# A change to a kernel

A Trainium2 kernel in raw Bass. Each change is traced through the code before it is run; then its result is given, and at the end why.

## The inputs

From the reference program:

~~~python
kernel_name = 'mk_macaron_d1_jaxref_r8_1b28fb'
~~~

The reference program's inputs, by name, type and shape:

~~~text
L0_attn_x: float32 [4, 512, 128]
L0_attn_in_proj_w: float32 [772, 128]
L0_attn_conv_w: float32 [512, 4]
L0_attn_conv_b: float32 [512]
L0_attn_dt_bias: float32 [4]
L0_attn_A_log: float32 [4]
L0_attn_D: float32 [4]
L0_attn_norm_w: float32 [256]
L0_attn_out_proj_w: float32 [128, 256]
L0_attn_ln_w: float32 [128]
L0_attn_ln_b: float32 [128]
L0_ffn_Wr: float32 [128, 8]
L0_ffn_br: float32 [8]
L0_ffn_W1: float32 [8, 128, 512]
L0_ffn_b1: float32 [8, 512]
L0_ffn_W2: float32 [8, 512, 128]
L0_ffn_b2: float32 [8, 128]
~~~

## The kernel

This version passes the check below. Parts that the changes do not touch are left out, as marked.

~~~python
import concourse.bass as bass
from concourse import mybir
from contextlib import ExitStack
F32 = mybir.dt.float32
F16 = mybir.dt.float16
BF16 = mybir.dt.bfloat16
I32 = mybir.dt.int32
U32 = mybir.dt.uint32
ALU = mybir.AluOpType
ACT = mybir.ActivationFunctionType
AX = mybir.AxisListType
ds = bass.ds
P = 128
BATCH, SEQ, D = 4, 512, 128
TOK = BATCH * SEQ
NT = TOK // P
NC = SEQ // P
# ... lines 18 to 27 left out
INNER, STATE, HEADS, HD, TAPS = 256, 128, 4, 64, 4
# ... lines 29 to 38 left out
Z0, DT0, X0 = 0, INNER, INNER + HEADS
WCOLS = 2 * INNER + 2 * STATE + HEADS
class Steps:
    def __init__(self, engine, sem):
        self.engine, self.sem, self.n = engine, sem, 0
# ... lines 44 to 67 left out
def row(tensor, t):
    return tensor[:, ds(t, 1), :].rearrange("p a c -> p (a c)")
def macaron_block(nc, x, in_proj_w, conv_w, conv_b, dt_bias, A_log, D_skip, norm_w, out_proj_w,
                  ln_w, ln_b, Wr, br, W1, b1, W2, b2, out):
    ctx = ExitStack()
    with ctx:
        def sb(name, shape, dt=F32):
            return ctx.enter_context(nc.sbuf_tensor(name, shape, dt))
        def sem(name):
            return ctx.enter_context(nc.semaphore(name))
        X = sb("X", [P, NT, D])
        XN = sb("XN", [P, NT, D])
        XNT = sb("XNT", [P, TOK])
# ... lines 81 to 87 left out
        in_rows_dt = sb("in_rows_dt", [HEADS, D])
        WT = sb("WT", [P, WCOLS])
        out_rows = sb("out_rows", [P, INNER])
        WoT = sb("WoT", [P, IC, D])
        cw = sb("cw", [P, TAPS, TAPS])
        cb = sb("cb", [P, TAPS])
        dtb = sb("dtb", [P, HEADS])
        alog = sb("alog", [P, HEADS])
        expA = sb("expA", [P, HEADS])
# ... lines 97 to 101 left out
        ident = sb("ident", [P, P])
        ones = sb("ones", [P, P])
        centre = sb("centre", [P, P])
        upto = sb("upto", [P, P])
        after = sb("after", [P, P])
# ... lines 107 to 168 left out
        dtr = sb("dtr", [P, NT, HEADS])
        sp = [sb(f"sp{k}", [P, NT, HEADS]) for k in range(5)]
        dt = sb("dt", [P, NT, HEADS])
        la = sb("la", [P, NT, HEADS])
        decay = sb("decay", [P, 3, NT, HEADS])
        dtd = sb("dtd", [P, NT, HEADS])
        acc = [XT_all[:, k * SEQ:(k + 1) * SEQ] for k in range(TAPS)]
        conv = [XT_all[:, (TAPS + k) * SEQ:(TAPS + k + 1) * SEQ] for k in range(TAPS)]
        gz = halves
# ... lines 178 to 181 left out
        seg_rhs = [sb(f"seg_rhs{u}", [P, HEADS, P]) for u in range(2)]
        eseg = [sb(f"eseg{u}", [P, HEADS, P]) for u in range(2)]
        mix = [sb(f"mix{u}", [P, HEADS, P]) for u in range(2)]
        spare = sb("spare", [P, 1])
        S = sb("S", [P, INNER])
# ... lines 187 to 193 left out
        PS = [ctx.enter_context(nc.psum_tensor(f"PS{i}", [P, 512], F32)) for i in range(8)]
        xn_dram = nc.dram_tensor("xn_rows", [TOK, D], F32, kind="Internal").ap()
        y_dram = nc.dram_tensor("y_rows", [SLOTS, D], F32, kind="Internal").ap()
        s_x = [sem(f"s_x{g}") for g in range(BATCH)]
        s_wr = sem("s_wr")
        s_par = sem("s_par")
        s_w = sem("s_w")
        s_const = sem("s_const")
        s_iota = sem("s_iota")
        s_prep = sem("s_prep")
        s_w1s = sem("s_w1s")
        s_pool = sem("s_pool")
# ... lines 206 to 212 stand in the diff
        s_var0 = sem("s_var0")
        s_root0 = sem("s_root0")
        s_root1 = sem("s_root1")
        s_root2 = sem("s_root2")
        s_root3 = sem("s_root3")
        s_var2 = sem("s_var2")
        s_var3 = sem("s_var3")
        s_nmu = sem("s_nmu")
        s_scaled = sem("s_scaled")
        s_added = sem("s_added")
        s_rs = sem("s_rs")
        s_xn = [sem("s_xn_dve"), sem("s_xn_act")]
        s_xnd = sem("s_xnd")
        s_lnT = sem("s_lnT")
        s_xnt = sem("s_xnt")
        s_small = sem("s_small")
# ... lines 229 to 254 left out
        s_yl = [sem(f"s_yl{g}") for g in range(BATCH)]
        s_gated = sem("s_gated")
        s_comb = sem("s_comb")
# ... lines 258 to 264 left out
        s_proj = sem("s_proj")
        s_tap = sem("s_tap")
        s_cv = sem("s_cv")
        s_silu = sem("s_silu")
# ... lines 269 to 282 left out
        s_kept = sem("s_kept")
        s_yt = sem("s_yt")
        s_yT = sem("s_yT")
        s_y2 = sem("s_y2")
        s_sq = sem("s_sq")
        s_sqs = sem("s_sqs")
        s_o = sem("s_o")
        s_oc = sem("s_oc")
        s_lnb = sem("s_lnb")
        block = ctx.enter_context(nc.Block())
        xf = x.rearrange("b s d -> (b s) d").rearrange("(t p) d -> p t d", p=P)
        of = out.rearrange("b s d -> (b s) d").rearrange("(t p) d -> p t d", p=P)
        N_CONST = 10
# ... lines 296 to 301 stand in the diff
        N_PARAMS = 13 + 2 * IC
        WR, PARAMS, WEIGHTS = 16 * 2, 16 * N_PARAMS, 16 * (1 + NE)
        def wait_xn(engine, g):
            if g in (1, 2):
                engine.wait_ge(s_xn[1], NT + g * NC)
            else:
                engine.wait_ge(s_xn[0], NC * (1 if g == 0 else 2))
        def load_outputs(engine, layer, groups):
            for u in range(YS_RING):
                engine.wait_ge(s_sc[u], 16 * ring_uses(u, YS_RING) * (layer + 1))
            rows = y_dram.rearrange("(p t k) d -> p t k d", t=NT, k=KTOP)
            for g in groups:
                tiles = slice(g * NC, (g + 1) * NC)
                engine.dma_start(Y[:, tiles, :, :].rearrange("p t k d -> p (t k d)"),
                                 rows[:, tiles, :, :].rearrange("p t k d -> p (t k d)")).then_inc(s_yl[g], 16)
        @block.sync
        def _(sp_):
            for g in range(BATCH):
                sp_.dma_start(X[:, g * NC:(g + 1) * NC, :], xf[:, g * NC:(g + 1) * NC, :]).then_inc(s_x[g], 16)
            params = [
# ... lines 322 to 324 left out
                (in_rows_dt[:], in_proj_w[INNER + CONV:INNER + CONV + HEADS, :]),
                (out_rows[:], out_proj_w),
                (cw[:], conv_w.rearrange("(c p) k -> p c k", p=P)),
                (vec_rows[NE * HC:NE * HC + TAPS, :], conv_b.rearrange("(c p) -> c p", p=P)),
                (vec_rows[NE * HC + TAPS:NE * HC + TAPS + IC, :], norm_w.rearrange("(c p) -> c p", p=P)),
                (vec_rows[NE * HC + TAPS + IC:VECS, :], b2),
# ... lines 331 to 344 left out
            for layer in range(2):
                sp_.wait_ge(s_te, layer + 1)
                sp_.wait_ge(s_w1s, 1)
                sp_.wait_ge(s_w, WEIGHTS)
                for j in range(SLOT_TILES):
                    w = j % TRIO
                    e = sp_.value_load(te_i[0:1, j:j + 1], min_val=0, max_val=NE - 1)
                    if layer * SLOT_TILES + j >= TRIO:
                        sp_.wait_ge(s_ytw, layer * SLOT_TILES + j - TRIO + 1)
                    sp_.dma_start(W2B[w][:], W2S[:, ds(e, 1), :].rearrange("p a d -> p (a d)")).then_inc(s_w2[w], 16)
                load_outputs(sp_, layer, range(BATCH))
            for g in range(BATCH):
                if g < BATCH - 1:
                    sp_.wait_ge(s_comb, 2 + g + 1)
                else:
# ... lines 360 to 365 stand in the diff
            return (decay[:, k, ds(q, 1), :].rearrange("p a h -> p (a h)").unsqueeze(2)
                    .broadcast_to([P, HEADS, HD]))
        @block.gpsimd
        def _(pool):
            g = nc.gpsimd
            st = Steps(pool, s_pool)
            st.done(g.memset(ones[:], 1.0))
            st.done(g.memset(ident[:], 0.0))
            st.done(g.memset(centre[:], -1.0 / D))
            st.settle()
            g.affine_select(out=ident[:], in_=ident[:], compare_op=ALU.not_equal, fill=1.0, base=0,
                            pattern=[[-1, P]], channel_multiplier=1).then_inc(s_const, 1)
            g.affine_select(out=centre[:], in_=centre[:], compare_op=ALU.not_equal, fill=1.0 - 1.0 / D, base=0,
# ... lines 379 to 392 left out
            small = dict(allow_small_or_imprecise_dtypes=True)
            g.iota(iota_e[:], pattern=[[1, NE]], base=0, channel_multiplier=0, **small).then_inc(s_const, 1)
            g.iota(iota_t[:], pattern=[[P, NT]], base=0, channel_multiplier=0, **small).then_inc(s_const, 1)
            g.iota(iota_st[:], pattern=[[1, SLOT_TILES]], base=0, channel_multiplier=0, **small).then_inc(s_const, 1)
            g.iota(iota_n[:], pattern=[[-1, P]], base=0, channel_multiplier=0, **small).then_inc(s_const, 1)
            g.iota(pair[:], pattern=[[1, KTOP], [KTOP, NT]], base=-MID_PAIR,
                   channel_multiplier=NG, **small).then_inc(s_const, 1)
            g.iota(iota_a[:], pattern=[[1, DENSE], [0, NG]], base=0, channel_multiplier=0, **small).then_inc(s_iota, 1)
            def experts(layer):
                pool.wait_ge(s_xnd, 16 * BATCH * (layer + 1))
# ... lines 403 to 416 left out
                                             ).then_inc(s_sc[u], 16)
            def add_output(k, g_, gated):
                xb = X[:, g_ * NC:(g_ + 1) * NC, :]
                pool.wait_ge(s_gated, gated)
                return g.tensor_tensor(xb, xb, (Y1, Y2)[k][:, g_ * NC:(g_ + 1) * NC, :], ALU.add)
            def root(out, square, least, lo, hi):
                st.link(g.tensor_scalar(rv[:, lo:hi], square, least, None, ALU.add))
                return g.tensor_tensor(out[:, lo:hi], rv[:, lo:hi], minus_half[:, lo:hi], ALU.pow)
            def root0(k):
                lo, hi = k * NC, (k + 1) * NC
                pool.wait_ge(s_var0, hi)
                root(rs, mv[:, lo:hi, 1], EPS, lo, hi).then_inc(s_root0, 1)
            def join_first():
# ... lines 430 to 435 stand in the diff
                pool.wait_ge(s_comb, 2)
                add_output(1, 3, 5).then_inc(s_comb_pool, 1)
                root0(2)
                root0(3)
            def join_last():
                st.link(add_output(0, 3, 6))
                add_output(1, 3, 7).then_inc(s_comb_pool, 1)
            def mixer():
                def segments(q, u):
                    if beyond(q, 2):
                        pool.wait_ge(s_seg, q - 1)
                    g.tensor_tensor(seg_rhs[u][:], upto[:].unsqueeze(1).broadcast_to([P, HEADS, P]),
                                    row(la, q).unsqueeze(2).broadcast_to([P, HEADS, P]), ALU.mult).then_inc(s_segr, 1)
                def mixing(q, u):
                    pool.wait_ge(s_gmm, q + 1)
                    pool.wait_ge(s_es, q + 1)
                    if beyond(q, 2):
                        pool.wait_ge(s_yp, q - 1)
                    g.tensor_tensor(mix[u][:], eseg[u][:], gm[u][:].unsqueeze(1).broadcast_to([P, HEADS, P]),
                                    ALU.mult).then_inc(s_mix, 1)
                def squares(q, u):
# ... lines 457 to 465 stand in the diff
                    lo, hi = FINAL[k]
                    pool.wait_ge(s_oc, hi)
                    root(rs1, O[:, lo:hi, D], INNER * EPS, lo, hi).then_inc(s_root1, 1)
                def root2(k):
                    lo, hi = FINAL[k]
                    pool.wait_ge(s_root1, k + 1)
                    pool.wait_ge(s_var2, hi)
                    root(rs2, mv2[:, lo:hi, 1], EPS, lo, hi).then_inc(s_root2, 1)
                def root3(k, ready):
                    lo, hi = FINAL[k]
                    pool.wait_ge(s_root2, k + 1)
                    pool.wait_ge(s_var3, ready)
# ... lines 478 to 482 left out
                def add_normed(k):
                    xb = X[:, k * NC:(k + 1) * NC, :]
                    pool.wait_ge(s_lnb, BATCH)
# ... lines 486 to 490 left out
                def batch(b, last_batch=False):
                    for c in range(NC):
                        q = b * NC + c
                        u = c % 2
                        if not (last_batch and c >= NC - 2):
                            segments(q + 2, u)
                        if beyond(q, 3):
                            squares(q - 3, 1 - u)
                        if (b, c) == (3, 0):
                            weigh(0)
                            add_normed(0)
                        mixing(q, u)
# ... lines 503 to 510 stand in the diff
                            root1(1)
                        elif (b, c) == (3, 1):
                            root2(1)
                            root3(0, 4)
                        elif (b, c) == (3, 2):
                            weigh(1)
                            add_normed(1)
                for b in range(BATCH):
                    batch(b, b == BATCH - 1)
                root1(2)
                squares(NT - 3, (NT - 3) % 2)
                root1(3)
# ... lines 523 to 526 left out
                root1(4)
                root2(3)
                root2(4)
                weigh(2)
                add_normed(2)
                root3(3, 10)
                root3(4, 12)
                root3(2, 16)
            experts(0)
            join_first()
            mixer()
            experts(1)
            join_last()
# ... lines 540 to 551 stand in the diff
                for t in range(g * NC, (g + 1) * NC):
                    last = mm(bank[:, t * width:(t + 1) * width], XNT[:, t * P:(t + 1) * P], rhs, start=True, stop=True)
                return last
            def logits(n, g):
                last = small(n, g, PS[LOGIT_BANK[g]], WrC[:], NE)
                if g:
                    last.then_inc(s_small, 1)
            def turn_last(k):
                lo, hi = FINAL[k]
                if k < BATCH - 1:
                    pe.wait_ge(s_added, k + 1)
                else:
                    pe.wait_ge(s_xf, hi - EARLIER)
                if k == 0:
                    pe.wait_ge(s_silu, BATCH * 6 - 1)
                for t in range(lo, hi):
                    last = nc.tensor.transpose(PS[TURN_BANK[k]][:, (t - lo) * P:(t - lo + 1) * P], X[:, t, :], ident[:])
                last.then_inc(s_lnT, 1)
            def logits_last(k):
                lo, hi = FINAL[k]
                pe.wait_ge(s_xnt, 2 * BATCH + TURN_AT[k])
                if k == 0:
                    pe.wait_ge(s_silu, BATCH * 6)
                elif k == 2:
                    pe.wait_ge(s_oc, NT)
                for t in range(lo, hi):
                    last = mm(PS[LAST_BANK[k]][:, t * NE:(t + 1) * NE], XNT[:, t * P:(t + 1) * P], WrC[:],
                              start=True, stop=True)
                if k != 3:
                    last.then_inc(s_small, 1)
            def first_logits():
                for g in range(BATCH):
                    pe.wait_ge(s_x[g], 16)
                    turn(0, g, X)
                    if g == 1:
                        pe.wait_ge(s_wr, WR)
                        pe.wait_ge(s_const, 2)
                        mm(PS[1][:, 0:NE], centre[:], WrS[:], start=True, stop=True).then_inc(s_wrm, 1)
                    if g == 2:
                        pe.wait_ge(s_wrc, 1)
                        logits(0, 0)
                        logits(0, 1)
                logits(0, 2)
                logits(0, 3)
            def last_logits():
                logits_last(1)
                keep_busy(14)
                turn_last(3)
                turn_last(4)
                logits_last(3)
                logits_last(4)
# ... lines 603 to 619 stand in the diff
                    nc.tensor.transpose(PS[6][:, c * P:(c + 1) * P], in_rows[:, c, :], ident[:])
                for c in range(2):
                    nc.tensor.transpose(PS[7][:, c * P:(c + 1) * P], in_rows[:, 4 + c, :], ident[:])
                nc.tensor.transpose(PS[7][:, 256:256 + HEADS], in_rows_dt[:], ident[0:HEADS, 0:HEADS])
                nc.tensor.transpose(PS[7][:, 260:260 + VECS], vec_rows[:], ident[0:VECS, 0:VECS])
                for c in range(IC):
                    last = nc.tensor.transpose(PS[5][:, c * P:(c + 1) * P], out_rows[:, c * P:(c + 1) * P], ident[:])
                last.then_inc(s_prep, 1)
            def experts(layer):
                pe.wait_ge(s_picks, layer + 1)
                mm(PS[4][:, 0:NE * NT], ones_bf[:], picks_bf[:], start=True, stop=True)
                mm(PS[3][:, 0:NE * NT], not_before_bf[:], picks_bf[:], start=True, stop=True).then_inc(s_cnt, 1)
                keep_busy(12)
                pe.wait_ge(s_w1s, 1)
                pe.wait_ge(s_oa, 2 * (layer + 1))
                for n, part in enumerate(PARTS):
                    pe.wait_ge(s_ob, 4 * layer + n + 1)
                    for q in range(part * QUARTER, (part + 1) * QUARTER):
                        last = mm(PS[5][:, 0:DENSE], onehot_b[:, q, :], onehot_a[:, :, q],
                                  start=(n == 0 and q % QUARTER == 0), stop=(n == 3 and q % QUARTER == QUARTER - 1))
                last.then_inc(s_idp, 1)
                keep_busy(14)
# ... lines 642 to 644 left out
                def arrive(g):
                    if G0 + g:
                        pe.wait_ge(s_xtc, G0 + g)
                    for k, i in enumerate(ARRIVALS[g]):
                        u = i % XG_RING
                        pe.wait_ge(s_gath[u], 16 * (layer * ring_uses(u, XG_RING) + i // XG_RING + 1))
                        last = nc.tensor.transpose(PS[0][:, k * P:(k + 1) * P],
                                                   XG[:, u, :], ident[:])
                    last.then_inc(s_xt, 1)
                def up(j):
# ... lines 655 to 661 left out
                    for half, ready in enumerate((s_upa, s_upb)):
                        for c in range(2):
                            h = 2 * half + c
                            last = mm(PS[2 + 2 * half + j % 2][:, c * P:(c + 1) * P], W1B[w][:, h * P:(h + 1) * P],
                                      XT_all[:, ds(start, P)], start=True, stop=True)
                        last.then_inc(ready, 1)
                def down(j):
# ... lines 669 to 674 left out
                    for c in range(HC):
                        last = mm(PS[1 + 6 * (j % 2)][:, 0:P], W2B[w][:, c * D:(c + 1) * D], H[w][:, c, :],
                                  start=(c == 0), stop=(c == HC - 1))
                    last.then_inc(s_y, 1)
                def leave(m):
# ... lines 680 to 682 left out
                    for k, i in enumerate(LEAVES[m]):
                        last = nc.tensor.transpose(PS[6][:, k * P:(k + 1) * P],
                                                   YT_all[:, i * P:(i + 1) * P], ident[:])
                    last.then_inc(s_yo, 1)
                for step in range(-2, SLOT_TILES):
                    if 0 <= step + 1 < SLOT_TILES:
                        up(step + 1)
                    for g in arrivals_at(step):
                        arrive(g)
                    if step < SLOT_TILES - 1:
                        for m in leaves_at(step):
                            leave(m)
                    if step >= 0:
                        down(step)
                for m in leaves_at(SLOT_TILES - 1) + leaves_at(SLOT_TILES):
                    leave(m)
            def mixer():
                def project(n, m):
# ... lines 701 to 712 stand in the diff
                    if beyond(q, 1):
                        pe.wait_ge(s_es, q)
                    mm(PS[5][:], after[:], seg_rhs[u][:].rearrange("p h t -> p (h t)"), start=True,
                       stop=True).then_inc(s_seg, 1)
                def batch(b, last_batch=False):
                    first = isinstance(b, int) and b == 0
                    def s1(c):
                        q = b * NC + c
                        tile = slice(c * P, (c + 1) * P)
                        if c == 0:
                            pe.wait_ge(s_silu, b * 6 + TAPS)
                        if c >= 2:
                            pe.wait_ge(s_xe, b * (NC - 1) + (c - 1))
                        elif not first:
# ... lines 727 to 730 left out
                        bank = PS[2 + c % 2]
                        for i in range(IC):
                            nc.tensor.transpose(bank[:, i * P:(i + 1) * P], conv[i][:, tile], ident[:])
                        mm(bank[:, INNER:INNER + P], conv[2][:, tile], conv[3][:, tile], start=True,
                           stop=True).then_inc(s_tr, 1)
                        if c < NC - 1:
                            if not (first and c == 0):
                                pe.wait_ge(s_bt, b * (NC - 1) + c)
                            if not first and c == 0:
                                pe.wait_ge(s_oc, q - 2)
                            if not first and c == 2:
                                pe.wait_ge(s_oc, q - 3)
                            nc.tensor.transpose(PS[4][:, 2 * P:3 * P], conv[2][:, tile], ident[:]).then_inc(s_trb, 1)
                    def s2(c):
# ... lines 745 to 751 stand in the diff
                               stop=False, skip_group_check=True)
                        pe.wait_ge(s_mix, q + 1)
                        pe.wait_ge(s_xd, q + 1)
                        for h in range(HEADS):
                            last = mm(PS[6][:, h * HD:(h + 1) * HD], mix[u][:, h, :], xdt[u][:, h * HD:(h + 1) * HD],
                                      start=False, stop=True, skip_group_check=True)
                        if c:
                            pe.wait_ge(s_S, b * (NC - 1) + c)
                            last = mm(PS[6][:, INNER:2 * INNER], conv[3][:, tile], S[:], start=True, stop=True,
                                      skip_group_check=True)
                        last.then_inc(s_yp, 1)
                        if c < NC - 1:
                            pe.wait_ge(s_bt, b * (NC - 1) + c + 1)
                            pe.wait_ge(s_xe, b * (NC - 1) + c + 1)
                            if not (first and c == 0):
# ... lines 767 to 769 left out
                            elif c == 0 and not first:
                                pe.wait_ge(s_y2, q)
                            mm(PS[7][:, INNER:2 * INNER], btok[u][:], xend[u][:], start=True, stop=True).then_inc(s_u, 1)
                    def s3(c):
                        q = b * NC + c
                        pe.wait_ge(s_yt, q + 1)
                        if not (first and c == 0):
                            pe.wait_ge(s_y2, q)
                        if c + 1 < NC - 1:
                            pe.wait_ge(s_S, b * (NC - 1) + (c + 2))
                        for i in range(IC):
                            last = nc.tensor.transpose(PS[7][:, i * P:(i + 1) * P], yt[c % 2][:, i * P:(i + 1) * P], ident[:])
                        last.then_inc(s_yT, 1)
                    if first:
                        pe.wait_ge(s_la, 1)
                        flat = la[:].rearrange("p t h -> p (t h)")
# ... lines 786 to 791 stand in the diff
                    if not last_batch:
                        project(b + 1, 0)
                    if first:
                        segments(1, 1)
                        pe.wait_ge(s_dece, 1)
                    for c in range(NC):
                        if c + 1 < NC:
                            s1(c + 1)
                        if c == NC - 1 and not last_batch:
                            segments(b * NC + c + 2, c % 2)
                        s2(c)
                        if not last_batch:
                            project(b + 1, c + 1)
                        elif c == 1:
                            turn_last(0)
                        elif c == 2:
# ... lines 808 to 811 left out
                            s3(c - 1)
                        if not (first and c < 2):
                            pe.wait_ge(s_bt, b * (NC - 1) + min(c + 2, NC - 1))
                            project_out(b * NC + c - 2, (c - 2) % NC)
                    if not last_batch:
                        project(b + 1, TAPS + 1)
                    s3(NC - 1)
                def project_out(q, c):
                    pe.wait_ge(s_y2, q + 1)
                    if beyond(q, 1):
                        pe.wait_ge(s_oc, q)
                    for i in range(IC):
                        mm(PS[4][:, 0:D], y2T[:, c, i, :], WoT[:, i, :], start=(i == 0), stop=(i == IC - 1))
# ... lines 825 to 832 stand in the diff
                project_out(NT - 2, NC - 2)
                project_out(NT - 1, NC - 1)
            pe.wait_ge(s_pool, 1)
            keep_busy(6)
            pe.wait_ge(s_const, 1)
            first_logits()
            pe.wait_ge(s_const, N_CONST)
            weights()
            experts(0)
            mixer()
            last_logits()
            experts(1)
        @block.scalar
        def _(act):
            A = nc.scalar.activation
            st = Steps(act, s_act)
            def apply(n, tiles):
                for t in tiles:
                    A(XN[:, t, :], X[:, t, :], ACT.Identity, bias=shift[:, t:t + 1],
                      scale=rs[:, t:t + 1]).then_inc(s_xn[1], 1)
            def store(n, g):
                act.wait_ge(s_xn[1], (n // 2) * (NT + 2 * NC) + (g + 1) * NC)
                act.dma_start(xn_dram.rearrange("(p t) d -> p t d", p=P)[:, g * NC:(g + 1) * NC, :],
# ... lines 856 to 862 stand in the diff
                    if g == 1:
                        act.wait_ge(s_wrm, 1)
                        A(WrC[:], PS[1][:, 0:NE], ACT.Copy).then_inc(s_wrc, 1)
                act.wait_ge(s_rs, 1)
                for g in range(BATCH):
                    apply(0, range(g * NC, (g + 1) * NC))
                    if g:
                        store(0, g - 1)
                store(0, BATCH - 1)
            def time_project(besides):
                act.wait_ge(s_xnd, 16 * BATCH)
                turned(1, 0)
                besides(0)
                besides(1)
# ... lines 877 to 881 left out
                besides(2)
                turned(1, 2)
                turned(1, 3)
            def turned_last(k):
                lo, hi = FINAL[k]
                act.wait_ge(s_lnT, 2 * BATCH + TURN_AT[k])
                A(XNT[:, lo * P:hi * P], PS[TURN_BANK[k]][:, 0:(hi - lo) * P], ACT.Copy).then_inc(s_xnt, 1)
            def normed(k):
                act.wait_ge(s_nmu, k + 1)
                for t in range(*FINAL[k]):
                    last = A(fin[:, t, :], res[:, t, :], ACT.Identity, bias=nmu[:, t:t + 1], scale=rs2[:, t:t + 1])
# ... lines 893 to 898 left out
            def last_logits():
# ... lines 900 to 911 left out
                store(2, BATCH - 1)
            def weights():
                act.wait_ge(s_prep, 1)
                act.wait_ge(s_par, PARAMS)
                st.done(A(WT[:, Z0:Z0 + INNER], PS[6][:, 0:INNER], ACT.Copy))
                st.done(A(WT[:, X0:X0 + INNER], PS[6][:, INNER:2 * INNER], ACT.Copy))
                st.done(A(WT[:, X0 + INNER:X0 + CONV], PS[7][:, 0:2 * P], ACT.Copy))
                st.done(A(WT[:, DT0:DT0 + HEADS], PS[7][:, 256:256 + HEADS], ACT.Copy))
                st.done(A(W1S[:, :, HID:W1W], PS[7][:, 260:260 + NE * HC].rearrange("p (e c) -> p e c", e=NE), ACT.Copy))
                st.done(A(cb[:], PS[7][:, 260 + NE * HC:260 + NE * HC + TAPS], ACT.Copy))
                st.done(A(nw[:], PS[7][:, 260 + NE * HC + TAPS:260 + NE * HC + TAPS + IC], ACT.Copy, scale=ROOT_INNER))
                st.done(A(W2S[:, :, HC * D:W2W], PS[7][:, 260 + NE * HC + TAPS + IC:260 + VECS].unsqueeze(2), ACT.Copy))
                st.done(A(expA[:], alog[:], ACT.Exp))
                st.settle()
                st.done(A(WoT[:, 0, :], PS[5][:, 0:P], ACT.Copy, scale=nw[:, 0:1]))
                st.settle()
                A(WoT[:, 1, :], PS[5][:, P:2 * P], ACT.Copy, scale=nw[:, 1:2]).then_inc(s_w1s, 1)
            def experts(layer):
                act.wait_ge(s_gd, layer + 1)
                A(ge[:], gd[:], ACT.Exp).then_inc(s_ge, 1)
                act.wait_ge(s_bf, layer + 1)
                for part in (k for k in PARTS if k):
                    own = slice(part * QUARTER, (part + 1) * QUARTER)
                    A(b_wide[:, own, :], b_f[:, own].unsqueeze(2).broadcast_to([P, QUARTER, P]),
                      ACT.Copy).then_inc(s_wide, 1)
# ... lines 937 to 940 left out
                def weights_of(j):
# ... lines 942 to 947 left out
                    A(W1B[w][:], W1S[:, ds(e, 1), :].rearrange("p a h -> p (a h)"), ACT.Copy).then_inc(s_w1, 1)
                def relu(j):
# ... lines 950 to 954 left out
                    for c in range(2):
                        last = A(H[w][:, 2 + c, :], PS[4 + j % 2][:, c * P:(c + 1) * P], ACT.Relu,
                                 bias=W1B[w][:, HID + 2 + c:HID + 3 + c])
                    last.then_inc(s_rb, 1)
                def copy_out(m):
# ... lines 960 to 966 left out
                    A(YS[:, u:u + n, :].rearrange("p t d -> p (t d)"), PS[6][:, 0:n * P],
                      ACT.Copy).then_inc(s_ysc, 1)
# ... lines 969 to 976 left out
                        for m in leaves_at(step):
                            copy_out(m)
                for m in leaves_at(SLOT_TILES - 1) + leaves_at(SLOT_TILES):
                    copy_out(m)
            def gated(layer, g, k):
                act.wait_ge(s_yl[g], 16 * (layer + 1))
                Yk = (Y1, Y2)[k]
                for t in range(g * NC, (g + 1) * NC):
                    last = A(Yk[:, t, :], Yk[:, t, :], ACT.Copy, scale=gate[:, k, t:t + 1])
                    if t < (g + 1) * NC - 1:
                        st.done(last)
                last.then_inc(s_gated, 1)
            def mixer():
                def tap(n, m):
                    k = BLOCKS[m]
                    act.wait_ge(s_proj, n * 6 + (m + 1))
                    if beyond(n, 1):
                        act.wait_ge(s_silu, n * 6 - 6 + (m + 1))
                    A(acc[m][:], PS[m % 2][:], ACT.Identity, bias=cb[:, k:k + 1],
                      scale=cw[:, k, TAPS - 1:TAPS]).then_inc(s_tap, 1)
                def silu(n, m):
                    if m < TAPS:
                        act.wait_ge(s_cv, n * TAPS + (m + 1))
                        if beyond(n, 1):
                            act.wait_ge(s_yp, n * NC)
# ... lines 1002 to 1008 stand in the diff
                        act.wait_ge(s_mix, q - 1)
                    A(eseg[u][:].rearrange("p h t -> p (h t)"), PS[5][:], ACT.Exp).then_inc(s_es, 1)
                def copy_out(q):
                    act.wait_ge(s_o, q + 1)
                    A(row(O, q), PS[4][:, 0:D + 1], ACT.Copy).then_inc(s_oc, 1)
                def load_table(function):
                    A(spare[:], ones[:, 0:1], function).then_inc(s_table, 1)
                def batch(b, last_batch=False):
                    first = isinstance(b, int) and b == 0
                    def copy_b(c):
                        act.wait_ge(s_trb, b * (NC - 1) + (c + 1))
                        if c >= 2:
                            act.wait_ge(s_u, b * (NC - 1) + (c - 1))
                        elif not first:
                            act.wait_ge(s_u, b * (NC - 1))
                        A(btok[c % 2][:], PS[4][:, 2 * P:3 * P], ACT.Copy).then_inc(s_bt, 1)
                    def squares(c):
                        q = b * NC + c
                        act.wait_ge(s_y2, q + 1)
                        if not (first and c < 2):
                            act.wait_ge(s_o, q - 1)
                        A(sq[c % 2][:], y2T[:, c, :, :], ACT.Square).then_inc(s_sq, 1)
                    copy_b(0)
                    if first:
                        act.wait_ge(s_dec, 1)
                        A(decay[:].rearrange("p k t h -> p (k t h)"), PS[3][:, 0:3 * NT * HEADS],
# ... lines 1035 to 1037 left out
                    for c in range(NC):
                        if c + 1 < NC - 1:
                            copy_b(c + 1)
                        if not last_batch:
                            tap(b + 1, c)
                            if c == 0 and not first:
# ... lines 1044 to 1046 left out
                        elif (b, c) == (3, 1):
# ... lines 1048 to 1050 left out
                        if c == NC - 1:
                            if not last_batch:
                                load_table(ACT.Silu)
                                for m in range(TAPS):
# ... lines 1055 to 1057 left out
                        if not (first and c < 2):
# ... lines 1059 to 1061 left out
                    if not last_batch:
                        silu(b + 1, TAPS)
                    squares(NC - 2)
                    if not last_batch:
                        silu(b + 1, TAPS + 1)
# ... lines 1067 to 1069 left out
                A(sp[1][:], sp[0][:], ACT.Exp, scale=-1.0).then_inc(s_spe, 1)
                tap(0, 3)
                for m in range(TAPS + 2):
                    silu(0, m)
                load_table(ACT.Exp)
                for b in range(BATCH):
                    batch(b, b == BATCH - 1)
# ... lines 1077 to 1095 left out
        def _(dve):
# ... lines 1097 to 1099 left out
            def rsqrt(r, val, tmp, besides=None):
                k = 0
                def link(instruction):
                    nonlocal k
                    st.done(instruction)
                    if besides:
                        besides(k)
# ... lines 1107 to 1117 left out
            def scales(lo, hi, besides=None):
# ... lines 1119 to 1123 left out
                rsqrt(rs[:, lo:hi], rv[:, lo:hi], rt[:, lo:hi], besides)
            def input_statistics(k):
                if k:
                    dve.wait_ge(s_comb_pool, k)
                else:
                    dve.wait_ge(s_comb, 1)
# ... lines 1130 to 1134 left out
            def norm(k):
                dve.wait_ge(s_root0, k + 1)
                dve.wait_ge(s_xnd, 16 * BATCH)
# ... lines 1138 to 1143 left out
            def parameters():
                dve.wait_ge(s_par, PARAMS)
                dve.wait_ge(s_w1s, 1)
                for c in range(IC):
                    st.done(v.tensor_scalar(diagD[:, c, :], ident[:], Dch[:, c:c + 1], None, ALU.mult))
                st.settle()
            def logits(ready, bank, lo, hi):
                dve.wait_ge(s_small, ready)
                st.link(v.tensor_tensor(lg[:, lo:hi, :],
                                        PS[bank][:, lo * NE:hi * NE].rearrange("p (t e) -> p t e", e=NE),
# ... lines 1154 to 1165 left out
            def route(layer):
# ... lines 1167 to 1176 left out
                st.link(v.tensor_tensor_scan(run[:].rearrange("p e t -> p (e t)"), ones[:, 0:NE * NT],
# ... lines 1178 to 1215 left out
                st.link(v.tensor_tensor_scan(end_e[:], ones[:, 0:NE], tiles_e[:], 0.0, ALU.mult, ALU.add))
# ... lines 1217 to 1230 left out
            def experts(layer):
# ... lines 1232 to 1249 left out
                def add_bias(j):
# ... lines 1251 to 1255 left out
                    v.tensor_scalar(YT_all[:, ds(start, P)], PS[1 + 6 * (j % 2)][:, 0:P], W2B[w][:, HC * D:W2W], None,
# ... lines 1257 to 1264 left out
            def combine(layer, g):
# ... lines 1266 to 1269 left out
                last.then_inc(s_comb, 1)
# ... lines 1271 to 1273 left out
            def first_choice(layer, g):
                dve.wait_ge(s_yl[g], 16 * (layer + 1))
                for t in range(g * NC, (g + 1) * NC):
                    side.done(add_choice(0, Y1, t))
            def time_steps(besides, meanwhile):
                def link(instruction):
                    st.done(instruction)
                    besides()
                    st.settle()
                dve.wait_ge(s_small, 4)
                st.link(v.tensor_tensor(dtr[:], PS[2][:, 0:NT * HEADS].rearrange("p (t h) -> p t h", h=HEADS),
                                        dtb[:].unsqueeze(1).broadcast_to([P, NT, HEADS]), ALU.add))
# ... lines 1286 to 1300 left out
                st.link(v.tensor_tensor(la[:], dt[:], expA[:].unsqueeze(1).broadcast_to([P, NT, HEADS]), ALU.mult))
# ... lines 1302 to 1327 left out
            def add_normed(k):
                side.settle()
                dve.wait_ge(s_root2, k + 1)
                dve.wait_ge(s_lnb, BATCH)
# ... lines 1332 to 1334 left out
            def outer_statistics(k):
                if k < BATCH - 1:
# ... lines 1337 to 1347 left out
            def choose(ready, bank, lo, hi):
                logits(ready, bank, lo, hi)
# ... lines 1350 to 1375 left out
            def mixer():
                def by_head(tensor, q):
                    return row(tensor, q).unsqueeze(2).broadcast_to([P, HEADS, HD])
                def tap(n, m, j):
                    back = TAPS - 1 - j
                    if j == 0:
                        dve.wait_ge(s_tap, n * TAPS + (m + 1))
                    else:
                        side.settle()
                    last = v.scalar_tensor_tensor(out=acc[m][:, back:SEQ], in0=PS[m % 2][:, 0:SEQ - back],
                                                  scalar=cw[:, BLOCKS[m], j:j + 1], in1=acc[m][:, back:SEQ],
                                                  op0=ALU.mult, op1=ALU.add)
                    if j < TAPS - 2:
# ... lines 1389 to 1391 left out
                def taps(n, m):
                    for j in range(TAPS - 1):
                        tap(n, m, j)
                def batch(b, last_batch=False):
                    first = isinstance(b, int) and b == 0
                    def d1(c):
# ... lines 1398 to 1400 left out
                        if not (first and c < 2):
                            dve.wait_ge(s_mix, q - 1)
                        v.tensor_tensor(gm[u][:], PS[2 + u][:, INNER:INNER + P], upto[:], ALU.mult).then_inc(s_gmm, 1)
                        if not (first and c < 2):
# ... lines 1405 to 1407 left out
                        if c < NC - 1:
                            if c >= 2:
                                dve.wait_ge(s_u, b * (NC - 1) + (c - 1))
                            elif not first:
# ... lines 1412 to 1414 left out
                    def d2(c, between):
# ... lines 1416 to 1430 left out
                        if not (first and c < 2):
# ... lines 1432 to 1438 left out
                    def d3(c):
                        q = b * NC + c
                        dve.wait_ge(s_yT, q + 1)
                        if c == 0:
                            dve.wait_ge(s_silu, (b + 1) * 6)
                        if not first:
                            dve.wait_ge(s_o, q - NC + 1)
                        v.tensor_tensor(y2T[:, c, :, :], PS[7][:, 0:INNER].rearrange("p (i t) -> p i t", i=IC),
                                        gz[:, :, ds(q, 1), :].rearrange("p i a t -> p i (a t)"), ALU.mult).then_inc(s_y2, 1)
                    d1(0)
                    for c in range(NC):
# ... lines 1450 to 1455 left out
                        elif (b, c) == (3, 1):
# ... lines 1457 to 1462 left out
                        elif (b, c) == (2, 0):
                            inner_statistics(0)
                        elif (b, c) == (2, 1):
                            negative_mean(0)
                        elif (b, c) == (3, 0):
                            outer_statistics(0)
                        elif (b, c) == (3, 1):
                            shifts(0)
                        elif (b, c) == (3, 2):
# ... lines 1472 to 1482 left out
                rest = [(2, j) for j in range(TAPS - 1)]
                time_steps(lambda: tap(0, *rest.pop(0)) if rest else None, lambda: taps(0, 3))
                assert not rest
                for b in range(BATCH):
                    batch(b, b == BATCH - 1)
# ... lines 1488 to 1491 left out
            for t in range(NT):
                on_arrival(t)
            scales(0, NT)
            minus_mean(0, NT)
            dve.wait_ge(s_wr, WR)
            dve.wait_ge(s_const, N_CONST)
            for part, (lo, hi) in enumerate(((0, 2 * NC), (2 * NC, EARLIER), (EARLIER, NT))):
                logits(part + 1, 2 - part, lo, hi)
                for t in range(lo, hi):
                    best(t)
                which(lo, hi)
            route(0)
# ... lines 1504 to 1511 stand in the diff
            dve.sem_inc(s_comb, 1)
            norm(0)
            input_statistics(1)
            input_statistics(2)
            input_shift(1)
            input_statistics(3)
            mixer()
            finish()
            route(1)
            experts(1)
            for g in range(BATCH - 1):
                combine(1, g)
_INS = ["L0_attn_x", "L0_attn_in_proj_w", "L0_attn_conv_w", "L0_attn_conv_b", "L0_attn_dt_bias", "L0_attn_A_log",
        "L0_attn_D", "L0_attn_norm_w", "L0_attn_out_proj_w", "L0_attn_ln_w", "L0_attn_ln_b", "L0_ffn_Wr", "L0_ffn_br",
        "L0_ffn_W1", "L0_ffn_b1", "L0_ffn_W2", "L0_ffn_b2"]
def kernel(**inputs):
# ... lines 1528 to 1537 left out
    out = nc.dram_tensor("out_x", (BATCH, SEQ, D), F32, kind="ExternalOutput").ap()
# ... lines 1539 to 1541 left out
~~~

## The check

Each version is built for the chip and then run in the instruction-level simulator with its race detector on. The run must end, and the outputs must be finite and agree with the reference within bounds. A version can fail by a data race, a semaphore race, a deadlock, NaN or inf, wrong values, a read of memory that it has not written, or a refusal by the build. The simulator fills memory that was never written with NaN and refuses most reads of bytes that still belong to an earlier tile.

## Change 1, to the kernel above

~~~diff
--- before.py
+++ after.py
@@ -206,7 +206,6 @@
         s_side = sem("s_side")
         s_dve = sem("s_dve")
         s_act = sem("s_act")
-        s_near = sem("s_near")
         s_xf = sem("s_xf")
         s_wrm = sem("s_wrm")
         s_wrc = sem("s_wrc")
@@ -296,6 +295,7 @@
         QUARTER = NG // 4
         PARTS = (1, 2, 0, 3)
         LOGIT_BANK = (2, 2, 1, 0)
+        NORM_BANK = ((3, 4, 5, 6), (3, 4, 5, 3))
         TURN_BANK = (0, 5, 6, 7, 3)
         LAST_BANK = (1, 2, 4, 0, 0)
         EARLIER = NT - NC
@@ -360,6 +360,8 @@
                     sp_.wait_ge(s_comb_pool, 4)
                 sp_.dma_start(of[:, g * NC:(g + 1) * NC, :], X[:, g * NC:(g + 1) * NC, :]).then_inc(s_out, 16)
             sp_.wait_ge(s_out, 16 * BATCH)
+        def project_bank(n, m):
+            return PS[2 + m] if n == 0 and m >= TAPS else PS[m % 2]
         def heads(ap):
             return ap.rearrange("p (h d) -> p h d", h=HEADS)
         def by_chunk(k, q):
@@ -430,6 +432,7 @@
                 st.link(add_output(0, 1, 1))
                 add_output(1, 1, 2).then_inc(s_comb_pool, 1)
                 root0(0)
+                wait_xn(pool, 0)
                 st.link(add_output(0, 2, 3))
                 add_output(1, 2, 4).then_inc(s_comb_pool, 1)
                 root0(1)
@@ -457,9 +460,9 @@
                     pool.wait_ge(s_sq, q + 1)
                     g.tensor_tensor(sq[u][:, 0, :], sq[u][:, 0, :], sq[u][:, 1, :], ALU.add).then_inc(s_sqs, 1)
                 pool.wait_ge(s_par, PARAMS)
-                for k in (2, 3):
-                    wait_xn(pool, k)
-                for k in range(BATCH):
+                def add_bias_ahead(k):
+                    for n in (2, 3):
+                        wait_xn(pool, n)
                     xb = X[:, k * NC:(k + 1) * NC, :]
                     g.tensor_tensor(xb, xb, lnb[:].unsqueeze(1).broadcast_to([P, NC, D]), ALU.add).then_inc(s_lnb, 1)
                 def root1(k):
@@ -503,8 +506,13 @@
                         if 0 < c < NC - 1:
                             pool.wait_ge(s_S, b * (NC - 1) + c)
                             g.tensor_tensor(heads(S_kept[:]), heads(S[:]), by_chunk(2, q), ALU.mult).then_inc(s_kept, 1)
-                        if (b, c) == (1, 3):
+                        if (b, c) == (0, 3):
+                            add_bias_ahead(0)
+                            add_bias_ahead(1)
+                        elif (b, c) == (1, 3):
                             root1(0)
+                            add_bias_ahead(2)
+                            add_bias_ahead(3)
                         elif (b, c) == (2, 2):
                             root2(0)
                         elif (b, c) == (2, 3):
@@ -540,12 +548,12 @@
         @block.tensor
         def _(pe):
             mm = nc.tensor.matmul
-            def keep_busy(n):
+            def keep_busy(n, bank=0):
                 for _ in range(n):
-                    mm(PS[0][:, 0:P], ones[:], ones[:], start=True, stop=True)
+                    mm(PS[bank][:, 0:P], ones[:], ones[:], start=True, stop=True)
             def turn(n, g, source):
                 for c in range(NC):
-                    last = nc.tensor.transpose(PS[3 + g][:, c * P:(c + 1) * P], source[:, g * NC + c, :], ident[:])
+                    last = nc.tensor.transpose(PS[NORM_BANK[n][g]][:, c * P:(c + 1) * P], source[:, g * NC + c, :], ident[:])
                 last.then_inc(s_lnT, 1)
             def small(n, g, bank, rhs, width):
                 pe.wait_ge(s_xnt, BATCH * n + g + 1)
@@ -603,17 +611,25 @@
                 turn_last(2)
                 logits_last(2)
             def time_project(besides):
-                pe.wait_ge(s_near, 1)
-                keep_busy(12)
+                pe.wait_ge(s_yl[0], 16)
+                keep_busy(26)
                 for k in range(BATCH):
                     wait_xn(pe, k)
                     turn(1, k, XN)
+                    if k < 2:
+                        keep_busy(2, 5)
                     if k == 0:
                         besides(0)
-                    last = small(1, k, PS[2], WT[:, DT0:DT0 + HEADS], HEADS)
-                    if k < 2:
-                        besides(k + 1)
-                last.then_inc(s_small, 1)
+                    if k != 2:
+                        small(1, k, PS[2], WT[:, DT0:DT0 + HEADS], HEADS)
+                    if k == 0:
+                        for m in (1, 4, 5):
+                            besides(m)
+                    elif k == 1:
+                        besides(2)
+                small(1, 2, PS[2], WT[:, DT0:DT0 + HEADS], HEADS).then_inc(s_small, 1)
+                besides(3)
+                keep_busy(16, 4)
             def weights():
                 pe.wait_ge(s_par, PARAMS)
                 for c in range(4):
@@ -701,12 +717,12 @@
                     k = BLOCKS[m]
                     if m == 0 and not beyond(n, 1):
                         pe.wait_ge(s_xnt, BATCH + 1)
-                    if m >= 2:
+                    if 2 <= m and (n or m < TAPS):
                         pe.wait_ge(s_cv, n * TAPS + (m - 1))
                     elif beyond(n, 1):
                         pe.wait_ge(s_silu, n * 6 - 1 + m)
                     w0 = X0 + k * P if k < TAPS else Z0 + (k - TAPS) * P
-                    mm(PS[m % 2][:], WT[:, w0:w0 + P], XNT[:, ds(n * SEQ, SEQ)], start=True,
+                    mm(project_bank(n, m)[:], WT[:, w0:w0 + P], XNT[:, ds(n * SEQ, SEQ)], start=True,
                        stop=True).then_inc(s_proj, 1)
                 def segments(q, u):
                     pe.wait_ge(s_segr, q + 1)
@@ -745,7 +761,9 @@
                         q = b * NC + c
                         tile = slice(c * P, (c + 1) * P)
                         u = c % 2
-                        if not (first and c == 0):
+                        if first and c == 0:
+                            pe.wait_ge(s_silu, 6)
+                        else:
                             pe.wait_ge(s_yt, q)
                         for i in range(IC):
                             mm(PS[6][:, i * P:(i + 1) * P], conv[i][:, tile], diagD[:, i, :], start=(i == 0),
@@ -786,6 +804,7 @@
                         for k, m in enumerate((upto, after, ones)):
                             last = mm(PS[3][:, k * NT * HEADS:(k + 1) * NT * HEADS], m[:], flat, start=True, stop=True)
                         last.then_inc(s_dec, 1)
+                        keep_busy(8, 4)
                     s1(0)
                     if first:
                         segments(0, 0)
@@ -825,8 +844,6 @@
                     pe.wait_ge(s_sqs, q + 1)
                     mm(PS[4][:, D:D + 1], sq[c % 2][:, 0, :], ones[:, 0:1], start=True, stop=True).then_inc(s_o, 1)
                 time_project(lambda m: project(0, m))
-                for m in range(3, TAPS + 2):
-                    project(0, m)
                 for b in range(BATCH):
                     batch(b, b == BATCH - 1)
                 turn_last(1)
@@ -856,7 +873,7 @@
                               XN[:, g * NC:(g + 1) * NC, :]).then_inc(s_xnd, 16)
             def turned(n, g):
                 act.wait_ge(s_lnT, BATCH * n + g + 1)
-                A(XNT[:, g * SEQ:(g + 1) * SEQ], PS[3 + g][:], ACT.Copy).then_inc(s_xnt, 1)
+                A(XNT[:, g * SEQ:(g + 1) * SEQ], PS[NORM_BANK[n][g]][:], ACT.Copy).then_inc(s_xnt, 1)
             def first_logits():
                 for g in range(BATCH):
                     turned(0, g)
@@ -1002,7 +1019,8 @@
                         A(conv[BLOCKS[m]][:], acc[m][:], ACT.Silu).then_inc(s_silu, 1)
                     else:
                         act.wait_ge(s_proj, n * 6 + (m + 1))
-                        A(gz[:, m - TAPS, ds(n * NC, NC), :].rearrange("p c t -> p (c t)"), PS[m % 2][:], ACT.Silu).then_inc(s_silu, 1)
+                        A(gz[:, m - TAPS, ds(n * NC, NC), :].rearrange("p c t -> p (c t)"), project_bank(n, m)[:],
+                          ACT.Silu).then_inc(s_silu, 1)
                 def decays(q, u):
                     act.wait_ge(s_seg, q + 1)
                     if beyond(q, 2):
@@ -1504,8 +1522,6 @@
             experts(0)
             parameters()
             combine(0, 0)
-            dve.wait_ge(s_comb, 1)
-            dve.sem_inc(s_near, 1)
             input_statistics(0)
             first_choice(0, 3)
             side.settle()
~~~

### Trace

1. Hunks in order:
   - `s_near` is removed.
   - `NORM_BANK` is added, with (3,4,5,6) for n=0 and (3,4,5,3) for n=1.
   - `project_bank` sends n=0, m=4 and 5 to PS[6] and PS[7].
   - `join_first` gains `wait_xn(pool, 0)`.
   - The lnb additions to X move from the mixer start to (0,3) and (1,3).
   - `keep_busy` gains a bank, and `turn` takes `NORM_BANK`.
   - PE `time_project` waits on s_yl[0] and changes the order of `small` and `besides`.
   - `project` loses the s_cv wait for n=0, m≥4, and takes `project_bank`.
   - PE `s2` waits on s_silu≥6 first, and `keep_busy(8, 4)` follows s_dec.
   - The loop of `project(0, m)` for m=3..5 is removed.
   - ACT `turned` and `silu` take the new banks.
   - DVE drops its s_near increment and the wait before it.

2. What replaces s_near? PE now waits `pe.wait_ge(s_yl[0], 16)`. `load_outputs` issues that DMA only after every `s_sc[u]` has reached its layer count. The scatters follow ACT's copies out of PS[6], whose guards are partly left out. PE's 26 matmuls into PS[0] come after its own expert work. PS[0]'s arrival readers fed the expert tiles that were scattered, so they have finished.

3. s_near also stood after DVE `parameters()`, which writes diagD. PE reads diagD in `s2`. `wait_xn(pe, 0)` needs s_xn[0]≥4, which comes from DVE `norm(0)`. That follows `parameters()` and its `st.settle()`, so diagD stays ordered.

4. Does turn(1,3) overwrite PS[3] while turned(1,0) still reads it? PE ran `small(1, 0, ...)` first, whose wait is `s_xnt, BATCH * n + g + 1` = 5, and turned(1,0) gives that fifth increment. Closed. turn(1,2) writes PS[5] after the two `keep_busy(2, 5)` calls, on the same engine, where matmuls complete in program order. `keep_busy(16, 4)` and `keep_busy(8, 4)` write PS[4] after `small(1, 1)` waited for s_xnt≥6, so turned(1,1) has read it.

5. Trace of the new PE order and s_proj:
   - k=0: turn 0, keep_busy, `besides(0)` makes s_proj 1. small(1,0) follows. Then `for m in (1, 4, 5)` makes s_proj 2, 3 and 4.
   - k=1: turn 1, keep_busy, small(1,1), then `besides(2)` makes s_proj 5.
   - k=2: turn 2 only.
   - k=3: turn 3, small(1,3).
   - After the loop: small(1,2) with s_small, then `besides(3)` makes s_proj 6.
   The issue order is 0,1,4,5,2,3. Before, it was 0,1,2,3,4,5.

6. Do the consumers still count by that order? ACT `tap` waits `act.wait_ge(s_proj, n * 6 + (m + 1))` and the diff leaves it alone. tap(0,0) needs 1 and tap(0,1) needs 2, both correct. tap(0,2) needs 3, which is now the completion of project(0,4) into PS[6]. tap(0,2) reads `PS[m % 2]` = PS[0], which project(0,2) writes as the fifth increment.

7. Could something else hold tap(0,2) back until project(0,2) is done? ACT's lines between `besides(1)` and `besides(2)` are partly left out, so that case is not settled alone. PE reaches `besides(2)` only after small(1,1), which waits for s_xnt≥6, that is ACT's turned(1,1). It also waits `s_cv` ≥ 1, DVE's finished tap 0. Both can come long after s_proj reads 4, so the printed wait gives no order.

8. tap(0,3) is a second case. On ACT it follows turned(1,3) and the `sp[1]` Exp, and waits for s_proj≥4. project(0,5) already gave 4 in k=0. PE issues project(0,3) into PS[1] last, after small(1,3), which waits for s_xnt≥8 (turned(1,3)), and after small(1,2). DVE's step-time work starts after `dve.wait_ge(s_small, 4)`, and small(1,2) gives that increment just before `besides(3)`. Even if the Exp waits for that work, it is ordered after small(1,2) and not after project(0,3). So ACT's read of PS[1] and PE's write have no semaphore between them.

9. Does DVE repair it? Its `tap` waits `s_tap, n * TAPS + (m + 1)` and then reads `PS[m % 2]` directly. s_tap only says that ACT's unguarded tap ran. DVE's reads of PS[0] for m=2 and PS[1] for m=3 are therefore just as unordered with PE's writes. The PSUM page of the Trainium skill says that two engines on one bank and quadrant at once raise a collision, and that reads then return wrong data.

10. Does it hang instead? project(0,2) needs s_cv≥1 and project(0,3) needs s_cv≥2. Those come from taps 0 and 1, whose projections are issued in k=0. silu(0,4) and silu(0,5) wait for s_proj≥5 and 6, and both counts are reached. No cycle appears.

11. `s2(0)` writes PS[6] after `pe.wait_ge(s_silu, 6)`, so silu(0,4) has read PS[6] and silu(0,5) has read PS[7]. That closes the new banks on the reader side.

12. `wait_xn(pool, 0)` needs DVE norm(0), which waits for s_root0≥1. Pool gave it one line earlier with `root0(0)`, and s_xnd comes from layer 0. No cycle shows. `add_bias_ahead` waits for XN groups 2 and 3; counts s_xn[1]≥NT+8 and s_xn[0]≥8 also cover groups 1 and 0, so all norm reads of X have ended. Later users wait for s_lnb≥BATCH, reached after (1,3).

13. Weighing: the new banks and the moved X additions have ordering lines. The projection order does not match the thresholds in ACT's `tap`. s_proj has one producer in program order, so the fault is an unordered PSUM access and not ambiguous increments. The tap(0,3) case rests on printed lines, and tap(0,2) likely meets it earlier. Values would be wrong as well, but the race detector should meet the unordered PS[0] or PS[1] read first. The forecast is a data race.

Verdict before the run: it fails with a data race (chance of passing: 5 in 100).

### Result

The version failed with a data race.

~~~text
PsumBankConflict: PSUM bank conflict (core 0): Activation READ(PS0) and the earlier PE WRITE(PS0) both use PSUM bank 0, partitions 0-31, and nothing orders them: the earlier instruction is PE instruction #536 and engine Activation is only synchronized with PE instructions through #529.
Prior Instruction I-3692 :  PE Matmult wait:S[s_cv]>=1 out=[dt.float32@PS0_set:[[512, 128], [1, 512]]] in=[dt.float32@XNT_set:[[2048, 128], [1, 512]], dt.float32@WT_set+260:[[772, 128], [1, 128]]] start_tensor_calc=True stop_tensor_calc=True tile_size=(128, 128) tile_position=(0, 0)  update:S[s_proj]++1
Current Instruction I-6822 : ACT Activation wait:S[s_proj]>=3 out=[dt.float32@XT_all_set+1024:[[4224, 128], [1, 512]]] in=[dt.float32@PS0_set:[[512, 128], [1, 512]], dt.float32@cb_set:[[4, 128], [1, 1]], dt.float32@cw_set+3:[[16, 128], [1, 1]], 0] func=ActivationFunctionType.Identity  update:S[s_tap]++1
~~~

## Trying a fix

Step 6 names the message's pair: ACT's `tap(0,2)` with `s_proj` >= 3 and PE #536, `project(0,2)` into PS0, whose update is the fifth; #529 is likely `project(0,4)`. Step 8 has the same slip for `tap(0,3)`. Thresholds must become 5 and 6.

~~~diff
--- before.py
+++ after.py
@@ -1007,5 +1007,5 @@
                 def tap(n, m):
                     k = BLOCKS[m]
-                    act.wait_ge(s_proj, n * 6 + (m + 1))
+                    act.wait_ge(s_proj, n * 6 + (m + 3 if n == 0 and m >= 2 else m + 1))
                     if beyond(n, 1):
                         act.wait_ge(s_silu, n * 6 - 6 + (m + 1))
~~~

For n=0 the waits become 1, 2, 5 and 6, matching the issue order 0,1,4,5,2,3; DVE follows through `s_tap`. The unchanged `silu` waits of 5 and 6 cover projections 4 and 5. `project(0,2)` and `project(0,3)` need only `s_cv` 1 and 2, from taps 0 and 1, so no cycle appears. The remaining risk is a hidden fault around the moved X additions or the new banks, whose guards are partly left out; a pass is likely. Chance of passing: 85 in 100.

The patched version passed the check.

The run confirms that counts 5 and 6 close both taps; it was not run on a chip. The patch cures the fault, keeps the new order and gives up nothing. Issuing projections 2 and 3 before 4 and 5 on PE would also make the old counts right, but it would give up the new order (not run). "#529 is likely `project(0,4)`" is false: four `small` and two `keep_busy` matmuls before #536 make it turn(1,1)'s last transpose. "need only `s_cv`" omits PE's earlier `s_xnt` waits, 6 and 8.

## Why change 1 failed

The deciding rule comes from the code: a count on one in-order producer identifies a projection only by its issue position. Before the change the order was 0 to 5, so m + 1 was right and protected both reads. A chip would be harmed: ACT could read PS[0] before the projection lands, or collide with PE, which the Trainium skill's PSUM page says raises an error and returns wrong read data (not run).

The trace in hindsight. Steps 5 and 6 decided it, and they hold: the issue order recounts as 0,1,4,5,2,3. Step 7 left open whether unprinted ACT lines hold tap(0,2) back; the message settles that they do not order it behind the projection. Step 8's second case is not named by the message; the patched version closes it too, with a threshold of 6. Step 9 is false for DVE's reads of PS[0]: the m=2 taps run inside `time_steps` after `dve.wait_ge(s_small, 4)`, and PE gives that increment with small(1,2), which it issues after project(0,2). Only DVE's reads of PS[1] for m=3 were unordered, because project(0,3) comes after small(1,2). Step 2 rested partly on guards in left-out lines; the patched version passes with the wait that step 2 discusses left as it was.

To carry over. When a change reorders the instructions that increment one shared semaphore, recount which increment each consumer's threshold now stands for, and check that it is the one that fills the bank the consumer reads, or a later one.
